# A change to a kernel

A Trainium2 kernel in Tile for eight cores. Each change is traced through the code before it is run; then its result is given, and at the end why.

## The inputs

From the reference program:

~~~python
kernel_name = 'mk_adaln_d1_jaxref_r4_1923bd'
~~~

The reference program's inputs, by name, type and shape, before any split over the cores:

~~~text
L0_attn_x: bfloat16 [2, 2048, 256]
L0_attn_Wq: bfloat16 [2, 128, 256]
L0_attn_Wk: bfloat16 [128, 256]
L0_attn_Wv: bfloat16 [128, 256]
L0_attn_Wo: bfloat16 [256, 256]
L0_ffn_Wg: bfloat16 [256, 8]
L0_ffn_bg: bfloat16 [8]
L0_ffn_Wt: bfloat16 [256, 1]
L0_ffn_bt: bfloat16 [1]
L0_ffn_W1: bfloat16 [8, 256, 1024]
L0_ffn_b1: bfloat16 [8, 1024]
L0_ffn_W2: bfloat16 [8, 1024, 256]
L0_ffn_b2: bfloat16 [8, 256]
L0_c: bfloat16 [2, 256]
L0_wmod: bfloat16 [256, 1536]
~~~

## The kernel

This version passes the check below.

~~~python
from contextlib import ExitStack
import numpy as np
import ml_dtypes
import concourse.bass as bass
from concourse import mybir
BF = mybir.dt.bfloat16
F32 = mybir.dt.float32
ACT = mybir.ActivationFunctionType
OP = mybir.AluOpType
AX = mybir.AxisListType
PSUM = bass.MemoryType.PSUM
NOSYNC = mybir.DependencyInfo(mybir.DependencyClass.NoSync, mybir.DependencyReason.DATA)
SYNC = mybir.DependencyInfo(mybir.DependencyClass.Sync, mybir.DependencyReason.DATA)
def input_shard_spec():
    return {"L0_attn_x": ("core_a", None, None), "L0_c": ("core_a", None)}
def _tables():
    hs = 128
    i = np.arange(hs // 2)
    theta = 10000.0 ** (-4.0 * i.astype(np.float32) / hs)
    tab = np.zeros((4, 128, 3, 512), np.float32)
    p = np.arange(128)
    for j in range(4):
        t = (512 * np.arange(4)[:, None] + 4 * p[None, :] + j).reshape(-1)
        ang = t[None, :].astype(np.float32) * theta[:, None].astype(np.float32)
        cos, sin = np.cos(ang), np.sin(ang)
        tab[j, 0::2, 0], tab[j, 1::2, 0] = cos, cos
        tab[j, 0::2, 1], tab[j, 1::2, 1] = -sin, sin
        for jp in range(4):
            tab[j, :, 2, jp * 128:(jp + 1) * 128] = (4 * p[:, None] + jp) <= (4 * p[None, :] + j)
    eye = np.eye(128, dtype=np.float32)
    swap = eye.reshape(128, 64, 2)[:, :, ::-1].reshape(128, 128)
    ident = np.concatenate([eye, swap], axis=1)
    bf = ml_dtypes.bfloat16
    return tab.reshape(4, 128, 1536).astype(bf), ident.astype(bf)
def kernel(tc, ins, outs):
    nc = tc.nc
    out = outs[0]
    x = ins["L0_attn_x"]
    tab_np, ident_np = _tables()
    tab_d = nc.inline_tensor(tab_np, name="ropemask")
    ident_d = nc.inline_tensor(ident_np, name="identswap")
    j = nc.sync.partition_id() % 4
    es = ExitStack()
    with es:
        cst = es.enter_context(tc.sbuf_pool(name="cst", bufs=1))
        sm = es.enter_context(tc.sbuf_pool(name="sm", bufs=2))
        ps = es.enter_context(tc.tile_pool(name="ps", bufs=1, space=PSUM))
        def big(name):
            return ps.tile([128, 4, 256], F32, name=name, tag="S", bufs=2)
        def mid(shape, dt, name):
            return ps.tile(shape, dt, name=name, tag="O", bufs=2)
        def misc(shape, dt, name):
            return ps.tile(shape, dt, name=name, tag="misc", bufs=2)
        es.enter_context(tc.manual_schedule())
        b4 = (nc.vector.partition_id() // 4) * 4
        nc.scalar.preload_act_table_set("natural_log_exp_and_others")
        cT = cst.tile([128, 2], BF, name="cT")
        ident = cst.tile([128, 256], BF, name="ident")
        wmod = cst.tile([128, 2, 1536], BF, name="wmod")
        wmv = ins["L0_wmod"].rearrange("(t p) n -> p t n", p=128)
        wq = cst.tile([128, 4, 256], BF, name="wq")
        xt = cst.tile([128, 4, 256], BF, name="xt")
        tab = cst.tile([128, 3, 512], BF, name="tab")
        wo = cst.tile([128, 2, 256], BF, name="wo")
        wgt = cst.tile([128, 2, 9], BF, name="wgt")
        bgt = cst.tile([1, 9], BF, name="bgt")
        b1r = cst.tile([64, 128], BF, name="b1r")
        b2t = cst.tile([8, 256], BF, name="b2t")
        xv = x[0].rearrange("(s p k) d -> p s k d", s=4, p=128, k=4)
        nc.scalar.dma_start(out=ident[:], in_=ident_d[:, :])
        nc.scalar.dma_start(out=wq[:, 2, :], in_=ins["L0_attn_Wk"][:, :])
        nc.scalar.dma_start(out=wq[:, 3, :], in_=ins["L0_attn_Wv"][:, :])
        for a in range(2):
            nc.sync.dma_start(out=xt[:, 2 * a:2 * a + 2, :],
                              in_=xv[:, 2 * a:2 * a + 2, bass.ds(j, 1), :].rearrange("p s k d -> p s (k d)"))
        nc.sync.dma_start(out=wmod[:, :, 0:512], in_=wmv[:, :, 0:512])
        nc.sync.dma_start(out=tab[:], in_=tab_d[bass.ds(j, 1), :, :].rearrange("o p n -> p (o n)"))
        nc.sync.dma_start(out=wmod[:, :, 512:1536], in_=wmv[:, :, 512:1536])
        nc.gpsimd.dma_start(out=cT[:], in_=ins["L0_c"].rearrange("o (t p) -> p (o t)", p=128))
        nc.gpsimd.dma_start(out=wq[:, 0:2, :], in_=ins["L0_attn_Wq"].rearrange("h k d -> k h d"))
        epst = cst.tile([128, 1], F32, name="epst")
        nc.vector.memset(epst[:], 1e-5)
        nhalf = cst.tile([128, 1], F32, name="nhalf")
        nc.gpsimd.memset(nhalf[:], -0.5)
        ee = cst.tile([128, 18], F32, name="ee")
        nc.gpsimd.memset(ee[:], float(np.e))
        ones = cst.tile([128, 128], BF, name="ones")
        nc.gpsimd.memset(ones[:], 1.0)
        Vc = cst.tile([128, 4, 4, 130], BF, name="Vc")
        nc.gpsimd.memset(Vc[:, :, :, 128:129], 1.0)
        nc.gpsimd.dma_start(out=wgt[:, :, 0:8], in_=ins["L0_ffn_Wg"].rearrange("(t p) n -> p t n", p=128))
        nc.gpsimd.dma_start(out=wgt[:, :, 8:9], in_=ins["L0_ffn_Wt"].rearrange("(t p) n -> p t n", p=128))
        nc.gpsimd.dma_start(out=bgt[:, 0:8], in_=ins["L0_ffn_bg"].rearrange("(o e) -> o e", o=1))
        nc.gpsimd.dma_start(out=bgt[:, 8:9], in_=ins["L0_ffn_bt"].rearrange("(o e) -> o e", o=1))
        nc.gpsimd.dma_start(out=wo[:], in_=ins["L0_attn_Wo"].rearrange("(t p) n -> p t n", p=128))
        nc.gpsimd.dma_start(out=b1r[:], in_=ins["L0_ffn_b1"].rearrange("e (f p) -> (e f) p", p=128))
        nc.gpsimd.dma_start(out=b2t[:], in_=ins["L0_ffn_b2"][:, :])
        W1 = [cst.tile([128, 2, 1024], BF, name=f"w1_{e}") for e in range(8)]
        W2 = [cst.tile([128, 8, 256], BF, name=f"w2_{e}") for e in range(8)]
        def load_w1(e):
            return nc.sync.dma_start(out=W1[e][:], in_=ins["L0_ffn_W1"][e].rearrange("(t p) f -> p t f", p=128))
        def load_w2(e):
            return nc.sync.dma_start(out=W2[e][:], in_=ins["L0_ffn_W2"][e].rearrange("(t p) d -> p t d", p=128))
        idn = ident[:, 0:128]
        swp = ident[:, 128:256]
        Kc = cst.tile([128, 4, 4, 128], BF, name="Kc")
        qT = cst.tile([128, 4, 2, 128], BF, name="qT")
        kv = [cst.tile([128, 256], BF, name=f"kv{s}") for s in range(4)]
        evr = [cst.tile([128, 8, 256], BF, name=f"evr{s}") for s in range(4)]
        fin = [cst.tile([128, 8, 256], BF, name=f"fin{s}") for s in range(4)]
        res = [cst.tile([128, 256], BF, name=f"res{s}") for s in range(4)]
        x1 = cst.tile([128, 4, 256], F32, name="x1")
        h2T = [cst.tile([128, 2, 256], BF, name=f"h2T{a}") for a in range(2)]
        acc = cst.tile([128, 4, 256], F32, name="acc")
        cc = es.enter_context(tc.collective(
            replica_groups=[list(range(8))],
            shared_outs=[t[:] for t in evr] + [t[:] for t in fin], sems=8))
        ce = sm.tile([128, 2], F32, name="ce")
        nc.scalar.activation(ce[:], cT[:], ACT.Exp, scale=-1.0)
        nc.vector.tensor_scalar_add(ce[:], ce[:], 1.0)
        nc.vector.reciprocal(ce[:], ce[:])
        sc = cst.tile([128, 2], BF, name="sc")
        nc.vector.tensor_mul(sc[:], cT[:], ce[:])
        wT = cst.tile([128, 2, 7, 128], BF, name="wT")
        def transpose_w(ws, lo, dt):
            pw = ps.tile([128, 4, 128], BF, name="pw", tag="S", bufs=2)
            for i, w in enumerate(ws):
                nc.tensor.transpose(pw[:, i, :], wq[:, w if w < 4 else w - 4, dt * 128:(dt + 1) * 128], idn if w < 4 else swp)
            nc.scalar.copy(out=wT[:, dt, lo:lo + len(ws), :], in_=pw[:, 0:len(ws), :])
        for dt in range(2):
            transpose_w((2, 6, 3), 0, dt)
        modc = cst.tile([128, 12], F32, name="modc")
        def mod_cols(cols):
            pm = misc([128, 8], F32, "pm")
            for i, col in enumerate(cols):
                for t in range(2):
                    nc.tensor.matmul(pm[:, i:i + 1], lhsT=wmod[:, t, col:col + 128], rhs=sc[:, t:t + 1],
                                     start=(t == 0), stop=(t == 1))
            return pm
        mv = cst.tile([128, 4, 2], F32, name="mv")
        lv = cst.tile([128, 4], F32, name="lv")
        rstd = cst.tile([128, 4], F32, name="rstd")
        xn = cst.tile([128, 4, 256], BF, name="xn")
        hT = [cst.tile([128, 2, 256], BF, name=f"hT{a}") for a in range(2)]
        def rope_mm(wi, wsi, a, tag="S"):
            pk = ps.tile([128, 2, 256], F32, name="pk", tag=tag, bufs=2)
            for v, w in enumerate((wi, wsi)):
                for dt in range(2):
                    nc.tensor.matmul(pk[:, v, :], lhsT=wT[:, dt, w, :], rhs=hT[a][:, dt, :], start=(dt == 0), stop=(dt == 1))
            return pk
        def rope_mul(pk, a):
            ra = sm.tile([128, 256], BF, name="ra")
            rb = sm.tile([128, 256], BF, name="rb")
            nc.vector.tensor_mul(ra[:], pk[:, 0, :], tab[:, 0, a * 256:(a + 1) * 256])
            nc.vector.tensor_mul(rb[:], pk[:, 1, :], tab[:, 1, a * 256:(a + 1) * 256])
            return ra, rb
        sts = [None] * 4
        def ln_stats(s):
            sts[s] = sm.tile([128, 6], F32, name="st", bufs=4)
            nc.vector.bn_stats(out=sts[s][:], in_=xt[:, s, :])
        def ln_rstd(a):
            for s in (2 * a, 2 * a + 1):
                nc.vector.bn_aggr(out=mv[:, s, :], in_=sts[s][:])
            sl = slice(2 * a, 2 * a + 2)
            nc.scalar.activation(lv[:, sl], mv[:, sl, 1], ACT.Ln, bias=epst[:])
            nc.scalar.activation(rstd[:, sl], lv[:, sl], ACT.Exp, scale=-0.5)
        def ln_apply(a):
            for s in (2 * a, 2 * a + 1):
                nc.vector.tensor_scalar(out=xn[:, s, :], in0=xt[:, s, :], scalar1=mv[:, s, 0:1],
                                        scalar2=rstd[:, s:s + 1], op0=OP.subtract, op1=OP.mult)
        def h_transpose(a):
            pt = mid([128, 2, 256], BF, "pt")
            for i in range(2):
                for dt in range(2):
                    nc.tensor.transpose(pt[:, dt, i * 128:(i + 1) * 128], xn[:, 2 * a + i, dt * 128:(dt + 1) * 128], idn)
            return pt
        def h_evac(a, pt):
            nc.scalar.activation(hT[a][:, 0, :], pt[:, 0, :], ACT.Identity, bias=modc[:, 0:1], scale=modc[:, 2:3])
            nc.vector.tensor_scalar(out=hT[a][:, 1, :], in0=pt[:, 1, :], scalar1=modc[:, 3:4], scalar2=modc[:, 1:2],
                                    op0=OP.mult, op1=OP.add)
        def v_mm(a):
            pv = misc([128, 2, 128], F32, "pv")
            for i in range(2):
                for dt in range(2):
                    nc.tensor.matmul(pv[:, i, :], lhsT=hT[a][:, dt, i * 128:(i + 1) * 128], rhs=wT[:, dt, 2, :],
                                     start=(dt == 0), stop=(dt == 1))
            return pv
        triggers = []
        def send_kv(a, pk, pv):
            for i in range(2):
                nc.scalar.copy(out=kv[2 * a + i][:, 128:256], in_=pv[:, i, :])
            ra, rb = rope_mul(pk, a)
            for i in range(2):
                s = 2 * a + i
                nc.vector.tensor_add(kv[s][:, 0:128], ra[:, i * 128:(i + 1) * 128], rb[:, i * 128:(i + 1) * 128])
                inc = cc.remote_dma_broadcast_einops(evr[s][:], kv[s][:], remote_sem=cc.sems[s], repeat="R p f -> S p R f")
                triggers.append(cc.last_trigger)
                cc.wait_inc(cc.sems[s], inc, acquire=[evr[s][:]])
        def q_rope(a, h, pq):
            ra, rb = rope_mul(pq, a)
            nc.vector.tensor_add(qT[:, 2 * a:2 * a + 2, h, :], ra[:].rearrange("p (s t) -> p s t", s=2),
                                 rb[:].rearrange("p (s t) -> p s t", s=2))
        gt = cst.tile([128, 4], F32, name="gt")
        gu = cst.tile([128, 4], F32, name="gu")
        gc = cst.tile([128, 4], F32, name="gc")
        wog = cst.tile([128, 2, 256], BF, name="wog")
        dg = cst.tile([128, 2, 128], BF, name="dg")
        woT = cst.tile([128, 2, 256], BF, name="woT")
        gbb = cst.tile([128, 256], BF, name="gbb")
        b1T = cst.tile([128, 64], F32, name="b1T")
        b2g = cst.tile([8, 256], BF, name="b2g")
        ln_stats(0)
        ln_stats(1)
        ln_rstd(0)
        for dt in range(2):
            transpose_w((0, 1, 4, 5), 3, dt)
        ln_apply(0)
        pm = mod_cols((0, 128, 256, 384))
        pt = h_transpose(0)
        ln_stats(2)
        nc.vector.tensor_copy(modc[:, 0:2], pm[:, 0:2])
        nc.vector.tensor_scalar_add(modc[:, 2:4], pm[:, 2:4], 1.0)
        h_evac(0, pt)
        ln_stats(3)
        ln_rstd(1)
        pk = rope_mm(0, 1, 0)
        pv = v_mm(0)
        send_kv(0, pk, pv)
        pq = rope_mm(3, 5, 0)
        pm = mod_cols((768, 896, 1024, 1152, 512, 640, 1280, 1408))
        pb1 = misc([128, 64], BF, "pb1")
        nc.tensor.transpose(pb1[:], b1r[:], ident[0:64, 0:64])
        ln_apply(1)
        pt = h_transpose(1)
        q_rope(0, 0, pq)
        h_evac(1, pt)
        pk = rope_mm(0, 1, 1)
        nc.scalar.copy(out=b1T[:], in_=pb1[:])
        nc.vector.tensor_copy(gc[:], pm[:, 4:8])
        nc.vector.tensor_copy(modc[:, 4:6], pm[:, 0:2])
        nc.vector.tensor_scalar_min(gu[:], gc[:], -0.25)
        nc.vector.tensor_scalar_add(modc[:, 6:8], pm[:, 2:4], 1.0)
        nc.vector.scalar_tensor_tensor(out=gt[:], in0=gc[:], scalar=0.25, in1=gu[:], op0=OP.max, op1=OP.subtract)
        nc.vector.scalar_tensor_tensor(out=gt[:], in0=gc[:], scalar=0.0, in1=gt[:], op0=OP.is_ge, op1=OP.mult)
        nc.vector.tensor_add(gc[:], gt[:], gu[:])
        for t in range(2):
            nc.scalar.mul(wog[:, t, :], wo[:, t, :], gc[:, t:t + 1])
        pv = v_mm(1)
        send_kv(1, pk, pv)
        for t in range(2):
            nc.scalar.mul(dg[:, t, :], idn, gc[:, 2 + t:3 + t])
        pq = rope_mm(4, 6, 0)
        q_rope(0, 1, pq)
        pq = [rope_mm(3, 5, 1, "O"), rope_mm(4, 6, 1, "O")]
        po = misc([128, 2, 256], BF, "po")
        for h in range(2):
            for t in range(2):
                nc.tensor.transpose(po[:, h, t * 128:(t + 1) * 128], wog[:, t, h * 128:(h + 1) * 128], idn)
        nc.scalar.copy(out=woT[:], in_=po[:])
        pg = misc([128, 256], F32, "pg")
        for t in range(2):
            nc.tensor.matmul(pg[:, t * 128:(t + 1) * 128], lhsT=ones[:], rhs=dg[:, t, :], start=True, stop=True)
        nc.scalar.copy(out=gbb[:], in_=pg[:])
        for e in range(8):
            for d in (load_w1(e), load_w2(e)):
                tc.add_manual_dep(d.ins, triggers[-1].ins.name, SYNC, reason="weights behind kv exchange")
        def copy_kv(s):
            src = evr[s][:, bass.ds(b4, 4), :]
            nc.vector.tensor_copy(Kc[:, s], src[:, :, 0:128])
            nc.vector.tensor_copy(Vc[:, s, :, 0:128], src[:, :, 128:256])
        mk = tab[:, 2, :].rearrange("p (a t) -> p a t", a=4)
        def scores(s, g):
            pS = big("pS")
            for jp in range(4):
                nc.tensor.matmul(pS[:, jp, :], lhsT=Kc[:, g, jp, :], rhs=qT[:, s].rearrange("p h t -> p (h t)"),
                                 start=True, stop=True)
            P = sm.tile([128, 4, 2, 128], BF, name="P", bufs=4)
            nc.scalar.activation(P[:].rearrange("p a h t -> p a (h t)"), pS[:], ACT.Exp, scale=float(128 ** -0.5))
            return P
        def mask(s, g, P):
            if g == s:
                for h in range(2):
                    nc.vector.tensor_mul(P[:, :, h, :], P[:, :, h, :], mk)
        def values(s, g, pO, P):
            for h in range(2):
                for jp in range(4):
                    nc.tensor.matmul(pO[:, h, 0:129], lhsT=P[:, jp, h, :], rhs=Vc[:, g, jp, 0:129],
                                     start=(g == 0 and jp == 0 and h == 0), stop=(g == s and jp == 3),
                                     skip_group_check=True)
        def post(s, pO):
            On = sm.tile([128, 2, 128], BF, name="On")
            rl = sm.tile([128, 2], F32, name="rl")
            nc.vector.reciprocal(rl[:], pO[:, :, 128])
            nc.vector.tensor_mul(On[:], pO[:, :, 0:128], rl[:].unsqueeze(2).to_broadcast([128, 2, 128]))
            yield
            pOT = misc([128, 256], BF, "pOT")
            for h in range(2):
                nc.tensor.transpose(pOT[:, h * 128:(h + 1) * 128], On[:, h, :], idn)
            OT = sm.tile([128, 256], BF, name="OT")
            nc.vector.tensor_copy(OT[:], pOT[:])
            yield
            py = misc([128, 256], F32, "py")
            for h in range(2):
                nc.tensor.matmul(py[:], lhsT=OT[:, h * 128:(h + 1) * 128], rhs=woT[:, h, :], start=(h == 0), stop=(h == 1))
            nc.vector.tensor_add(x1[:, s, :], py[:], xt[:, s, :])
            st = sm.tile([128, 6], F32, name="st", bufs=4)
            m2 = sm.tile([128, 2], F32, name="m2")
            rs2 = sm.tile([128, 1], F32, name="rs2")
            nc.vector.bn_stats(out=st[:], in_=x1[:, s, :])
            nc.vector.bn_aggr(out=m2[:], in_=st[:])
            nc.gpsimd.tensor_scalar_add(rs2[:], m2[:, 1:2], 1e-5)
            nc.gpsimd.tensor_tensor(rs2[:], rs2[:], nhalf[:, 0:1], op=OP.pow)
            yield
            yield
            xn2 = sm.tile([128, 256], BF, name="xn2")
            nc.vector.tensor_scalar(out=xn2[:], in0=x1[:, s, :], scalar1=m2[:, 0:1], scalar2=rs2[:],
                                    op0=OP.subtract, op1=OP.mult)
            yield
            ph = misc([128, 256], BF, "ph")
            for t in range(2):
                nc.tensor.transpose(ph[:, t * 128:(t + 1) * 128], xn2[:, t * 128:(t + 1) * 128], idn)
            hs = slice((s % 2) * 128, (s % 2 + 1) * 128)
            nc.scalar.activation(h2T[s // 2][:, 0, hs], ph[:, 0:128], ACT.Identity, bias=modc[:, 4:5], scale=modc[:, 6:7])
            nc.vector.tensor_scalar(out=h2T[s // 2][:, 1, hs], in0=ph[:, 128:256], scalar1=modc[:, 7:8], scalar2=modc[:, 5:6],
                                    op0=OP.mult, op1=OP.add)
            if s % 2:
                yield
                yield from router(s // 2)
        ww = cst.tile([128, 4, 8], F32, name="ww")
        def router(a):
            pl = misc([128, 2, 16], F32, "pl")
            for i in range(2):
                for t in range(2):
                    nc.tensor.matmul(pl[:, i, 0:9], lhsT=h2T[a][:, t, i * 128:(i + 1) * 128], rhs=wgt[:, t, :],
                                     start=(t == 0), stop=False)
                nc.tensor.matmul(pl[:, i, 0:9], lhsT=ones[0:1, :], rhs=bgt[:], start=False, stop=True)
            lg = sm.tile([128, 2, 9], F32, name="lg")
            mx = sm.tile([128, 2], F32, name="mx")
            nc.vector.tensor_reduce(out=mx[:], in_=pl[:, :, 0:8], axis=AX.X, op=OP.max)
            nc.vector.tensor_tensor(lg[:, :, 0:8], pl[:, :, 0:8], mx[:].unsqueeze(2).to_broadcast([128, 2, 8]), op=OP.subtract)
            nc.vector.tensor_scalar_mul(lg[:, :, 8:9], pl[:, :, 8:9], -1.0)
            ex = sm.tile([128, 2, 9], F32, name="ex")
            if a == 0:
                nc.scalar.activation(ex[:], lg[:], ACT.Exp)
            else:
                nc.gpsimd.tensor_tensor(ex[:], ee[:].rearrange("p (a b) -> p a b", a=2), lg[:], op=OP.pow)
                yield
                yield
            yield
            w = ww[:, 2 * a:2 * a + 2, :]
            ssum = sm.tile([128, 2, 2], F32, name="ssum")
            nc.vector.tensor_reduce(out=ssum[:, 0, :], in_=ex[:, :, 0:8], axis=AX.X, op=OP.add)
            nc.vector.tensor_scalar(out=ssum[:, 1, :], in0=ex[:, :, 8], scalar1=8.0, scalar2=8.0, op0=OP.mult, op1=OP.add)
            nc.vector.reciprocal(ssum[:], ssum[:])
            nc.vector.tensor_mul(w, ex[:, :, 0:8], ssum[:, 0, :].unsqueeze(2).to_broadcast([128, 2, 8]))
            nc.vector.tensor_sub(w, w, ssum[:, 1, :].unsqueeze(2).to_broadcast([128, 2, 8]))
            nc.vector.tensor_scalar_max(w, w, 0.0)
            wsum = sm.tile([128, 2], F32, name="wsum")
            wz = sm.tile([128, 2], F32, name="wz")
            nc.vector.tensor_reduce(out=wsum[:], in_=w, axis=AX.X, op=OP.add)
            nc.vector.tensor_single_scalar(wz[:], wsum[:], 0.0, op=OP.is_equal)
            nc.vector.tensor_add(wsum[:], wsum[:], wz[:])
            nc.vector.reciprocal(wsum[:], wsum[:])
            nc.vector.tensor_mul(w, w, wsum[:].unsqueeze(2).to_broadcast([128, 2, 8]))
            wwb = sm.tile([128, 2, 8], BF, name="wwb")
            nc.vector.tensor_copy(wwb[:], w)
            yield
            wwT = sm.tile([8, 256], BF, name="wwT")
            pwt = misc([8, 256], BF, "pwt")
            for i in range(2):
                nc.tensor.transpose(pwt[:, i * 128:(i + 1) * 128], wwb[:, i, :], idn)
            nc.vector.tensor_copy(wwT[:], pwt[:])
            yield
            for i in range(2):
                s = 2 * a + i
                pb = misc([128, 256], F32, "pb")
                nc.tensor.matmul(pb[:], lhsT=wwT[:, i * 128:(i + 1) * 128], rhs=b2g[:], start=True, stop=True)
                nc.vector.tensor_add(acc[:, s, :], pb[:], x1[:, s, :])
        active = []
        def step():
            for g in list(active):
                try:
                    next(g)
                except StopIteration:
                    active.remove(g)
        H1 = {}
        def layer1(a, e, between=lambda: None):
            h1 = sm.tile([128, 8, 256], BF, name="h1", bufs=3)
            H1[a, e] = h1
            for q in range(2):
                p1 = big("p1")
                for f4 in range(4):
                    f = q * 4 + f4
                    for t in range(2):
                        nc.tensor.matmul(p1[:, f4, :], lhsT=W1[e][:, t, f * 128:(f + 1) * 128], rhs=h2T[a][:, t, :],
                                         start=(t == 0), stop=(t == 1))
                for f4 in range(4):
                    f = q * 4 + f4
                    nc.scalar.activation(h1[:, f, :], p1[:, f4, :], ACT.Gelu_apprx_tanh,
                                         bias=b1T[:, e * 8 + f:e * 8 + f + 1])
                between()
        def layer2(a, e):
            for i in range(2):
                s = 2 * a + i
                p2 = mid([128, 256], F32, "p2")
                for f in range(8):
                    nc.tensor.matmul(p2[:], lhsT=H1[a, e][:, f, i * 128:(i + 1) * 128], rhs=W2[e][:, f, :],
                                     start=(f == 0), stop=(f == 7))
                dst = acc[:, s, :] if e < 7 else res[s][:]
                nc.vector.scalar_tensor_tensor(out=dst, in0=p2[:], scalar=ww[:, s, e:e + 1], in1=acc[:, s, :],
                                               op0=OP.mult, op1=OP.add)
                if e == 7:
                    inc = cc.remote_dma_broadcast_einops(fin[s][:], res[s][:], remote_sem=cc.sems[4 + s],
                                                         repeat="R p f -> S p R f")
                    cc.wait_inc(cc.sems[4 + s], inc, acquire=[fin[s][:]])
                    nc.sync.dma_start(
                        out=out[:, s * 512:(s + 1) * 512, :].rearrange("b (p k) d -> p b (k d)", k=4),
                        in_=fin[s][:].rearrange("p (b k) d -> p b (k d)", b=2))
        def scale_w2(e):
            nc.vector.tensor_mul(W2[e][:], W2[e][:], gbb[:].unsqueeze(1).to_broadcast([128, 8, 256]))
        units = [(s, g) for s in range(4) for g in range(s + 1)]
        copy_kv(0)
        pOs = {}
        Pt = {0: scores(*units[0])}
        copy_kv(1)
        Pt[1] = scores(*units[1])
        for h in range(2):
            q_rope(1, h, pq[h])
        for u, (s, g) in enumerate(units):
            if u in (1, 2):
                copy_kv(u + 1)
            mask(s, g, Pt[u])
            if u + 2 < len(units):
                Pt[u + 2] = scores(*units[u + 2])
            step()
            if g == 0:
                pOs[s] = mid([128, 2, 256], F32, "pO")
            values(s, g, pOs[s], Pt.pop(u))
            if g == s:
                active.append(post(s, pOs[s]))
                next(active[-1])
            if u == 3:
                nc.vector.tensor_mul(b2g[:], b2t[:], gbb[0:8, :])
        seq = [(a, e) for a in range(2) for e in range(8)]
        layer1(*seq[0], between=step)
        scale_w2(0)
        for n in range(1, 16):
            layer1(*seq[n], between=step)
            layer2(*seq[n - 1])
            if seq[n][0] == 0:
                scale_w2(seq[n][1])
        layer2(*seq[15])
~~~

## The check

Each version is built for the chip and then run in the instruction-level simulator with its race detector on. The run must end, and the outputs must be finite and agree with the reference within bounds. A version can fail by a data race, a semaphore race, a deadlock, NaN or inf, wrong values, a read of memory that it has not written, or a refusal by the build. The simulator fills memory that was never written with NaN and refuses most reads of bytes that still belong to an earlier tile. Tile gives a tile its slot at its first write; tiles of one tag take their slots in the order in which the code first writes them, while other ready work may be reordered; a deadlock over slots is found when the kernel is built.

## Change 1, to the kernel above

~~~diff
--- before.py
+++ after.py
@@ -293,6 +293,7 @@
             nc.vector.reciprocal(rl[:], pO[:, :, 128])
             nc.vector.tensor_mul(On[:], pO[:, :, 0:128], rl[:].unsqueeze(2).to_broadcast([128, 2, 128]))
             yield
+            yield
             pOT = misc([128, 256], BF, "pOT")
             for h in range(2):
                 nc.tensor.transpose(pOT[:, h * 128:(h + 1) * 128], On[:, h, :], idn)
@@ -323,9 +324,6 @@
             nc.scalar.activation(h2T[s // 2][:, 0, hs], ph[:, 0:128], ACT.Identity, bias=modc[:, 4:5], scale=modc[:, 6:7])
             nc.vector.tensor_scalar(out=h2T[s // 2][:, 1, hs], in0=ph[:, 128:256], scalar1=modc[:, 7:8], scalar2=modc[:, 5:6],
                                     op0=OP.mult, op1=OP.add)
-            if s % 2:
-                yield
-                yield from router(s // 2)
         ww = cst.tile([128, 4, 8], F32, name="ww")
         def router(a):
             pl = misc([128, 2, 16], F32, "pl")
@@ -340,13 +338,9 @@
             nc.vector.tensor_tensor(lg[:, :, 0:8], pl[:, :, 0:8], mx[:].unsqueeze(2).to_broadcast([128, 2, 8]), op=OP.subtract)
             nc.vector.tensor_scalar_mul(lg[:, :, 8:9], pl[:, :, 8:9], -1.0)
             ex = sm.tile([128, 2, 9], F32, name="ex")
-            if a == 0:
-                nc.scalar.activation(ex[:], lg[:], ACT.Exp)
-            else:
-                nc.gpsimd.tensor_tensor(ex[:], ee[:].rearrange("p (a b) -> p a b", a=2), lg[:], op=OP.pow)
+            nc.gpsimd.tensor_tensor(ex[:], ee[:].rearrange("p (a b) -> p a b", a=2), lg[:], op=OP.pow)
+            for _ in range(3):
                 yield
-                yield
-            yield
             w = ww[:, 2 * a:2 * a + 2, :]
             ssum = sm.tile([128, 2, 2], F32, name="ssum")
             nc.vector.tensor_reduce(out=ssum[:, 0, :], in_=ex[:, :, 0:8], axis=AX.X, op=OP.add)
@@ -384,21 +378,24 @@
                 except StopIteration:
                     active.remove(g)
         H1 = {}
-        def layer1(a, e, between=lambda: None):
-            h1 = sm.tile([128, 8, 256], BF, name="h1", bufs=3)
-            H1[a, e] = h1
+        def layer1_chunk(a, e, q):
+            if q == 0:
+                H1[a, e] = sm.tile([128, 8, 256], BF, name="h1", bufs=3)
+            h1 = H1[a, e]
+            p1 = big("p1")
+            for f4 in range(4):
+                f = q * 4 + f4
+                for t in range(2):
+                    nc.tensor.matmul(p1[:, f4, :], lhsT=W1[e][:, t, f * 128:(f + 1) * 128], rhs=h2T[a][:, t, :],
+                                     start=(t == 0), stop=(t == 1))
+            for f4 in range(4):
+                f = q * 4 + f4
+                nc.scalar.activation(h1[:, f, :], p1[:, f4, :], ACT.Gelu_apprx_tanh,
+                                     bias=b1T[:, e * 8 + f:e * 8 + f + 1])
+            step()
+        def layer1(a, e):
             for q in range(2):
-                p1 = big("p1")
-                for f4 in range(4):
-                    f = q * 4 + f4
-                    for t in range(2):
-                        nc.tensor.matmul(p1[:, f4, :], lhsT=W1[e][:, t, f * 128:(f + 1) * 128], rhs=h2T[a][:, t, :],
-                                         start=(t == 0), stop=(t == 1))
-                for f4 in range(4):
-                    f = q * 4 + f4
-                    nc.scalar.activation(h1[:, f, :], p1[:, f4, :], ACT.Gelu_apprx_tanh,
-                                         bias=b1T[:, e * 8 + f:e * 8 + f + 1])
-                between()
+                layer1_chunk(a, e, q)
         def layer2(a, e):
             for i in range(2):
                 s = 2 * a + i
@@ -433,6 +430,8 @@
             if u + 2 < len(units):
                 Pt[u + 2] = scores(*units[u + 2])
             step()
+            if u == 9:
+                layer1_chunk(0, 0, 0)
             if g == 0:
                 pOs[s] = mid([128, 2, 256], F32, "pO")
             values(s, g, pOs[s], Pt.pop(u))
@@ -442,11 +441,17 @@
             if u == 3:
                 nc.vector.tensor_mul(b2g[:], b2t[:], gbb[0:8, :])
         seq = [(a, e) for a in range(2) for e in range(8)]
-        layer1(*seq[0], between=step)
+        active.append(router(0))
+        layer1_chunk(0, 0, 1)
         scale_w2(0)
-        for n in range(1, 16):
-            layer1(*seq[n], between=step)
-            layer2(*seq[n - 1])
-            if seq[n][0] == 0:
-                scale_w2(seq[n][1])
-        layer2(*seq[15])
+        for n in range(1, 18):
+            if n < 16:
+                layer1(*seq[n])
+            if n == 2:
+                step()
+            if n == 4:
+                active.append(router(1))
+            if n >= 2:
+                layer2(*seq[n - 2])
+            if n < 8:
+                scale_w2(n)
~~~

### Trace

**1. The diff, hunk by hunk.**
- `post`: one more `yield` between the `On` write and `pOT` (tag misc). `On` (sm, 2 slots) lives one step longer.
- `post` tail: the call into `router(s // 2)` is gone.
- `router`: `ex` now always comes from `nc.gpsimd.tensor_tensor(... op=OP.pow)`, then three yields for both values of `a`.
- `layer1` is split into `layer1_chunk(a, e, q)`. It touches `h1` (3 slots), `p1` (tag S, 2 slots of two banks) and `h2T[a]`, and calls `step()` itself.
- Unit loop: `layer1_chunk(0, 0, 0)` at u == 9.
- Tail: `router(0)` and `router(1)` are appended by hand, `layer2` trails by two, there is an extra `step()` at n == 2, and `scale_w2(n)` runs for n < 8.

**2. Segments of `post`.** Calls to `next` do this: 1 `On`; 2 nothing; 3 `pOT`, `OT`; 4 `py`, `x1`, `m2`, `rs2`; 5 nothing; 6 `xn2`; 7 `ph`, `h2T`, end. Units run (0,0), (1,0), (1,1), (2,0), (2,1), (2,2), (3,0) to (3,3), so posts start at the ends of u = 0, 2, 5, 9.
- post(0): calls 1 to 7 at u = 0, 1, 2, 3, 4, 5, 6.
- post(1): u = 2, 3, 4, 5, 6, 7, 8.
- post(2): u = 5, 6, 7, 8, 9, then call 6 in the chunk's own step at u = 9.
- post(3): call 1 at the end of u = 9.

**3. Does the early chunk read `h2T[0]` before it is written?** The chunk's matmuls take `rhs=h2T[a][:, t, :]`, all 256 columns. Columns 0 to 127 come from post(0) call 7 at u = 6, and 128 to 255 from post(1) call 7 at u = 8. Both stand in the code before u = 9, so the tracked dependency runs from write to read. `W1[0]` was loaded by `load_w1(0)` much earlier in the code, and its DMA hangs on `triggers[-1]`, which does not depend on the attention loop. `b1T` was copied in the prologue. The margin is one unit.

**4. PSUM at u = 9.** S holds two slots of two banks (128 × 4 × 256 fp32 is 4 KiB per partition), O two banks, misc two: eight banks. The last `pS` tiles, for units 8 and 9, were written at u = 6 and u = 7, and each was read by Exp inside `scores`. So `p1` takes the slot of unit 8's `pS`, whose reader is already earlier on ScalarE. The accumulation group of `pO(3)` is open across the chunk, but it is in an O bank. The Trainium skill limits the clearing done by a first matmul to the bank it writes, so `p1` leaves `pO(3)` alone.

**5. Order after the loop.** `active` is [post(2), post(3), router(0)].
- `layer1_chunk(0, 0, 1)`: post(2) call 7 (end), post(3) call 2, router(0) call 1.
- n = 1, two steps: post(3) calls 3, 4; router(0) calls 2, 3.
- n = 2, two steps: post(3) calls 5, 6; router(0) calls 4, 5.
- Extra `step()`: post(3) call 7, router(0) call 6.

`router` calls are: 1 logits and `ex`; 2 and 3 nothing; 4 `ww`, `wwb`; 5 `wwT`; 6 `acc`, end. Is `acc[:, 0:2]` written before `layer2(0, 0)`? Call 6 occurs in the extra step, and `if n >= 2: layer2(*seq[n - 2])` follows it. Without that step the seed would be missing; with it the count is exactly six.

**6. `router(1)`.** It is appended after `layer1(0, 4)`. n = 5 gives calls 1, 2; n = 6 calls 3, 4; n = 7 calls 5, 6. It needs `h2T[1]`, finished at n = 2 by post(3) call 7, and `x1[:, 2:4]`, finished at n = 1. `layer1(1, 0)` is at n = 8 and `layer2(1, 0)` at n = 10, both later. `b2g` was written at u = 3, before either router's call 6.

**7. Is there a slot cycle over `h1`?** With a lag of two, at n = 2 the tiles of n = 0, 1, 2 fill three slots. At n = 3 the fourth tile needs the slot of n = 0, whose last reader `layer2(0, 0)` was issued at n = 2. A middle trip, n = 9: tile 9 reuses tile 6, read by `layer2` at n = 8. The last, n = 15, reuses tile 12, read at n = 14. n = 16 and 17 allocate none and drain seq[14] and seq[15]. Three slots are exactly enough.

**8. Other rotating tiles.** `On(2)` at u = 5 reuses `On(0)`, last read at u = 2; `On(3)` at u = 9 reuses `On(1)`, last read at u = 4, so the extra yield fits. `m2` and `rs2` of post(2), at u = 8, reuse those of post(0), read at u = 5. `xn2` lives from call 6 to call 7, and no more than two posts overlap there. Every misc tile of `post` and `router` (`pOT`, `py`, `ph`, `pl`, `pwt`, `pb`) is evacuated within the call that writes it, so two slots turn over in code order. The first `p2`, at n = 2, takes the slot of `pO(2)`, whose readers came at u = 5.

**9. `scale_w2`.** `W2[0]` is scaled after the second chunk, `W2[n]` at the end of iteration n for n = 1 to 7. `layer2` of expert n first runs at n + 2 for a = 0 and at n + 10 for a = 1. Each expert is scaled once, before every read, and `gbb` is long written.

**10. The pow on GpSimd for a = 0.** Operands `ee`, `lg` and `ex` are fp32 SBUF tiles; PSUM is not touched, as the skill demands of GpSimd. `ee` is 18 wide, matching 2 × 9. The base is e, so the value equals the Exp it replaces, and the same line already served a = 1. Readers are VectorE instructions in call 4, ordered by tracked dependencies.

**11. ScalarE and the exchange.** All Exp of `scores` is issued by u = 7; Gelu starts at u = 9; Identity and copies follow. No Exp follows Gelu. The `e == 7` branch moves to n = 9 and n = 17 with its semaphores `cc.sems[4 + s]`, one broadcast each, unchanged.

**12. Weighing.** No fault was found. The riskiest new accesses are `layer2(0, 0)` reading `acc` and `ww`, closed by the extra `step()` at n == 2, and the u == 9 chunk reading `h2T[0]`, closed by post(1)'s seventh call at u = 8. The forecast is a pass.

Verdict before the run: it passes the check (chance of passing: 92 in 100).

### Result

The version passed the check.

## Why change 1 passed

A near version read memory that it had not written, or went out of bounds:

~~~text
concourse.bass_interp.WorkerFailure: Worker process crashed during simulation: 1 (exit code 1), 2 (exit code 1), 3 (exit code 1), 4 (exit code 1), 5 (exit code 1), 6 (exit code 1), 7 (exit code 1), 8 (exit code 1)
Worker 1 raised RuntimeError: Attempt to read data for sbuf tensor acc_185 (id: 59) accessed memory that's uninitialized
(The other workers' errors are in this exception's `raised`, and on stderr.)
~~~

From that version to this one:

~~~diff
--- before.py
+++ after.py
@@ -360,5 +360,4 @@
             nc.vector.tensor_copy(wwb[:], w)
             yield
-            yield
             wwT = sm.tile([8, 256], BF, name="wwT")
             pwt = misc([8, 256], BF, "pwt")
@@ -366,5 +365,4 @@
                 nc.tensor.transpose(pwt[:, i * 128:(i + 1) * 128], wwb[:, i, :], idn)
             nc.vector.tensor_copy(wwT[:], pwt[:])
-            yield
             yield
             for i in range(2):
@@ -444,13 +442,16 @@
                 nc.vector.tensor_mul(b2g[:], b2t[:], gbb[0:8, :])
         seq = [(a, e) for a in range(2) for e in range(8)]
+        active.append(router(0))
         layer1_chunk(0, 0, 1)
-        active.append(router(0))
         scale_w2(0)
-        for n in range(1, 16):
-            layer1(*seq[n])
-            if n == 3:
+        for n in range(1, 18):
+            if n < 16:
+                layer1(*seq[n])
+            if n == 2:
+                step()
+            if n == 4:
                 active.append(router(1))
-            layer2(*seq[n - 1])
-            if seq[n][0] == 0:
-                scale_w2(seq[n][1])
-        layer2(*seq[15])
+            if n >= 2:
+                layer2(*seq[n - 2])
+            if n < 8:
+                scale_w2(n)
~~~

The weakest place is the seed of `acc`. `layer2` reads `in1=acc[:, s, :]` and `scalar=ww[:, s, e:e + 1]`. For s = 0 and 1, `acc` is first written in the last segment of `router(0)`.

In the passing version that is segment 6. `active.append(router(0))` stands before `layer1_chunk(0, 0, 1)`, which runs segment 1. Trips n = 1 and n = 2 run 2 to 5, and the `step()` under `if n == 2` runs 6. Only then does `if n >= 2` issue `layer2(0, 0)`.

In the near version two more `yield` lines made `acc` segment 8, and the append came after the chunk. At n = 1 only segments 1 and 2 had run when `layer2(*seq[n - 1])` read `acc`. Segment 8 came at n = 4. The message, "sbuf tensor acc_185 ... uninitialized", fits; the reading instruction is not named, but only `layer2` reads `acc`, and this is its first call. `ww`, written in segment 4, was unwritten too.

The deciding rule comes from the code and the check: Tile orders a read only behind a write already traced, and generator segments are traced as `step()` reaches them. Restoring the two yields alone would put `acc` at n = 3, still after `layer2(0, 0)` (not run).

On a chip. No chip run of this version is shown, and a pass in the simulator leaves that open.

The trace in hindsight. The forecast was right, and step 5 decided it: six segments against six steps, the sixth from the extra `step()`, before `layer2(0, 0)`. The recount agrees, and its remark "Without that step the seed would be missing" follows from five steps being too few.

Step 10 overstates: "the value equals the Exp it replaces". Pow on GpSimd and the ScalarE table are different evaluations; the skill measures `exp` up to 165 ULP off, so the values need not be equal, and the run shows only that the outputs stay within bounds.

Step 11's "Identity and copies follow" is half wrong for ScalarE: Identity does follow, but the last `nc.scalar.copy` writes `gbb`, before the unit loop.

The pass settles the `h1` and PSUM slot doubts of steps 4, 7 and 8.

To carry over. When a change alters the yields of a generator that seeds an accumulator, or moves its append or its first consumer, count segments against `step()` calls up to that consumer; the seed must be traced before the first read.
